# A change to a kernel

A Trainium2 kernel in raw Bass. Each change is traced through the code before it is run; then its result is given, and at the end why.

## The inputs

From the reference program:

~~~python
kernel_name = 'mk_decoder_postln_d2_seqx_r8_9ed643'
~~~

The reference program's inputs, by name, type and shape:

~~~text
x: float32 [4, 512, 128]
ctx_1024: float32 [4, 77, 128]
mask_BxSxS2_ik1: int32 [4, 512, 77]
L0_attn_w_in: float32 [128, 384]
L0_attn_b_in: float32 [384]
L0_attn_w_conv: float32 [384, 1, 3]
L0_attn_b_conv: float32 [384]
L0_attn_w1: float32 [3, 64]
L0_attn_b1: float32 [64]
L0_attn_w2: float32 [64, 64]
L0_attn_b2: float32 [64]
L0_attn_w3: float32 [64, 128]
L0_attn_filt_bias: float32 [128]
L0_attn_w_out: float32 [128, 128]
L0_attn_b_out: float32 [128]
L0_xattn_gamma: float32 [128]
L0_xattn_beta: float32 [128]
L0_ffn_w1: float32 [512, 128]
L0_ffn_b1: float32 [512]
L0_ffn_w2: float32 [128, 512]
L0_ffn_b2: float32 [128]
L1_attn_W_in: float32 [128, 512]
L1_attn_W_delta: float32 [256, 256]
L1_attn_b_delta: float32 [256]
L1_attn_W_B: float32 [256, 16]
L1_attn_W_C: float32 [256, 16]
L1_attn_A_log: float32 [256, 16]
L1_attn_D_param: float32 [256]
L1_attn_W_out: float32 [256, 128]
L1_xattn_Wq: float32 [128, 16, 64]
L1_xattn_Wk: float32 [128, 16, 64]
L1_xattn_Wv: float32 [128, 16, 64]
L1_xattn_Wo: float32 [16, 64, 128]
L1_xattn_bo: float32 [128]
L1_xattn_gq: float32 [64]
L1_xattn_gk: float32 [64]
L1_ffn_w_q: float32 [2048, 128]
L1_ffn_keys: float32 [8, 32, 2, 128]
L1_ffn_expert_down: float32 [1024, 128]
L1_ffn_expert_up: float32 [1024, 128]
L1_ffn_norm_w: float32 [128]
~~~

## The kernel

This version passes the check below. Parts that the changes do not touch are left out, as marked.

~~~python
from contextlib import ExitStack
import numpy as np
import concourse.bass as bass
from concourse import mybir
ALU = mybir.AluOpType
ACT = mybir.ActivationFunctionType
AX = mybir.AxisListType
F32 = mybir.dt.float32
BF16 = mybir.dt.bfloat16
I32 = mybir.dt.int32
P = 128
MASKED = -9000000000000000.0
ROUND = 12582912.0
def spread(ap, axis, n):
    dims = [list(d) for d in ap.ap]
    dims.insert(axis, [0, n])
    return bass.AP(ap.tensor, ap.offset, dims)
class Signals:
    def __init__(self, eng, step=None):
        self.eng, self.step, self.steps, self.seen = eng, step, 0, {}
    def next(self, sem, n=1):
        key = sem.name if hasattr(sem, "name") else str(sem)
        self.seen[key] = self.seen.get(key, 0) + n
        self.eng.wait_ge(sem, self.seen[key])
    def link(self, instruction):
        self.steps += 1
        instruction.then_inc(self.step, 1)
        self.eng.wait_ge(self.step, self.steps)
def decoder(nc, x, ctx_1024, mask_BxSxS2_ik1, L0_attn_w_in, L0_attn_b_in, L0_attn_w_conv,
# ... lines 30 to 36 left out
    B, S, D = x.shape
    C = ctx_1024.shape[1]
    NB = S // P
    FW = L0_attn_w2.shape[0]
    F = L0_ffn_w1.shape[0]
    FK = F // P
    DI = L1_attn_W_delta.shape[0]
    DJ = DI // P
    NS = L1_attn_W_B.shape[1]
    H, E = L1_xattn_Wq.shape[1:]
    HP = H * E // P
    PH, NK = L1_ffn_keys.shape[:2]
    NE = L1_ffn_expert_down.shape[0]
    EB = NE // P
    TOP = 8
    CANDIDATES = [(0, 1, 8), (1, 4, 4), (4, 8, 1)]
    NC = sum((i1 - i0) * nj for i0, i1, nj in CANDIDATES)
    LANES = 2
    LAG = 0
    WB = 5
    GB = 3
    POOL_LANE = 0
    PE_PAIRS = ()
    PE_HEADS = tuple(h + a for h in PE_PAIRS for a in range(2))
    ACT_HEADS = (4, 7)
    SLACK = -2.0 ** -20
    assert D == P and DJ == 2 and NE == NK * NK and 3 * 2 * NS <= P and F <= 512
    h_pad = nc.dram_tensor("h_pad", (3 * P,), F32, kind="Internal").ap()
    with ExitStack() as ctx:
        def sb(name, shape, dt=F32):
            return ctx.enter_context(nc.sbuf_tensor(name, shape, dt))
        def sem(name):
            return ctx.enter_context(nc.semaphore(name))
        def lanes(make, name, *a):
            return [make(f"{name}{s}", *a) for s in range(LANES)]
        PS = [ctx.enter_context(nc.psum_tensor(f"ps{s}", [P, 4, 512], F32)) for s in range(LANES)]
        ident = sb("ident", [P, P])
        ident_bf = sb("ident_bf", [P, P], BF16)
        ones = sb("ones", [P, P])
        pair_pick = sb("pair_pick", [P, HP, H])
        minus_half = sb("minus_half", [P, 64])
        row_pick = sb("row_pick", [96, 2 * NS, P], BF16)
        key_pick = sb("key_pick", [P, NK, NK])
        w_in = sb("w_in", [P, 2, P])
        conv_w = sb("conv_w", [P, 3, 3])
        conv_b = sb("conv_b", [P, 3])
        in_b = sb("in_b", [P, 3])
        f_w1 = sb("f_w1", [3, FW])
        f_b1 = sb("f_b1", [FW, 1])
# ... lines 86 to 130 left out
        X = lanes(sb, "x", [P, NB, P])
        R = lanes(sb, "r", [P, NB, P])
        R2 = lanes(sb, "r2", [P, NB, P])
        XT = lanes(sb, "xT", [P, S])
        CT = lanes(sb, "c", [C, P])
        CTT = lanes(sb, "cT", [P, C])
        MK = lanes(sb, "mask", [P, NB, C], I32)
        BNS = lanes(sb, "bns", [P, NB, 6])
        MV = lanes(sb, "mv", [P, NB, 2])
        VE = lanes(sb, "ve", [P, 64])
        RS = lanes(sb, "rs", [P, 64])
        ST = lanes(sb, "st", [P, 6, NB])
        WORDS = 14300
        mem = lanes(sb, "mem", [P, WORDS])
        def carve(arena, sizes):
            at, pieces = 0, {}
            for name, (rows, shape, dt) in sizes.items():
                n = int(np.prod(shape))
                words = n if dt is not BF16 else n // 2
                piece = arena[0:rows, at:at + words]
                if dt is BF16:
                    piece = piece.bitcast(BF16)
                if len(shape) > 1:
                    axes = "abcd"[:len(shape)]
                    piece = piece.rearrange(f"p ({' '.join(axes)}) -> p {' '.join(axes)}",
                                            **dict(zip(axes[1:], shape[1:])))
                pieces[name] = piece
                at += words
            assert at <= arena.shape[1], (at, arena.shape)
            return pieces
        def per_lane(**sizes):
            made = [carve(mem[s], sizes) for s in range(LANES)]
            return [[m[name] for m in made] for name in sizes]
# ... lines 164 to 167 left out
        _, LG, LE, PT = per_lane(
# ... lines 169 to 177 left out
        _, CSB = per_lane(front=(P, (7 * DJ * S + S // 2,), F32), csb=(P, (S,), F32))
        _, dA = per_lane(front=(P, (3 * DJ * S,), F32), da=(P, (2, DJ, S), F32))
        AT, SC, MX, RD = per_lane(
            at=(C, (2, 2, S), F32), sc=(P, (GB, 2, NB, C), F32), mx=(P, (2, NB), F32), rd=(P, (GB, 2, NB), F32))
        squares_end = HP * S + S
        assert squares_end >= 4 * S + GB * (2 * NB * C + 2 * NB) + 2 * NB
        _, AQ, KT, VW = per_lane(
            front=(P, (squares_end,), F32), aq=(P, (HP, S), F32), kt=(P, (HP, C), F32), vw=(C, (H, P), F32))
        KN, KQ = per_lane(kn=(C, (H, E), F32), kq=(C, (H, E), F32))
        QSQ, = per_lane(qsq=(P, (HP, S), F32))
        _, SSQ = per_lane(front=(P, (HP * S,), F32), ssq=(H, (S,), F32))
        SIM, OS, SUMS, T8, TT, TH, WH, GT, HWT, SIMT = per_lane(
            sim=(P, (NB, 2 * PH * NK), F32), os=(P, (NB, P), F32), sums=(P, (PH, NC), F32),
            t8=(P, (2, PH, TOP), F32), tt=(P, (PH, TOP), F32), th=(P, (PH,), F32),
            wh=(P, (WB, NE), F32), gt=(P, (EB, S), F32), hwT=(P, (EB, P), F32),
            simT=(P, (2, PH // 2, P), F32))
        prep = carve(mem[0], dict(q1_w=(P, (FK, P), F32), q2_w=(P, (F,), F32), q_t=(P, (F,), F32),
                                  p_q=(P, (2 * PH, P), F32), p_keys=(P, (2, 2, P), F32),
                                  p_keysT=(P, (4, P), F32), p_down=(P, (EB, P), F32), a_v=(P, (H * E,), F32),
                                  a_vT=(P, (HP, P), F32), a_o=(P, (HP, P), F32),
                                  q1_n=(P, (FK, P), BF16), q2_n=(P, (F,), BF16),
                                  taps=(P, (2 * P,), F32)))
# ... lines 200 to 220 left out
        def column(ap):
            return ap.rearrange("(p o) -> p o", o=1)
        def row(ap):
            return ap.rearrange("(o p) -> o p", o=1)
        def down(ap, n=P):
            return bass.AP(ap.tensor, ap.offset, [[0, n], *[list(d) for d in ap.ap]])
# ... lines 227 to 272 left out
        ALL_LOADED = 16 * len(loads)
        ALL_LATE = 16 * len(late_loads)
        with nc.Block() as block:
            @block.sync
            def _(sp):
                with nc.allow_non_contiguous_dma("small vectors down the partitions"):
                    for to, of in loads[0::2]:
                        sp.dma_start(to, of).then_inc(p_load, 16)
                    for to, of in late_loads:
                        sp.dma_start(to, of).then_inc(p_late, 16)
                sp.wait_ge(p_hrow, 1)
                sp.dma_start(row(h_pad), f_row[:]).then_inc(p_toe, 16)
                sp.wait_ge(p_toe, 16)
                sp.dma_start(taps[:], bass.AP(h_pad.tensor, 0, [[1, P], [1, 2 * P]])).then_inc(p_toe, 16)
            @block.gpsimd
            def _(pool):
                w = Signals(pool, p_step_pool)
                w.link(nc.gpsimd.memset(minus_half[:], -0.5))
                w.link(nc.gpsimd.memset(ones[:], 1.0))
                w.link(nc.gpsimd.memset(ident[:], 0.0))
                w.link(nc.gpsimd.affine_select(out=ident[:], in_=ident[:], compare_op=ALU.not_equal,
                                               fill=1.0, base=0, pattern=[[-1, P]], channel_multiplier=1))
                w.link(nc.gpsimd.memset(row_pick[:], 0.0))
                for g in range(3):
                    w.link(nc.gpsimd.affine_select(
                        out=row_pick[:], in_=row_pick[:], compare_op=ALU.not_equal, fill=1.0,
                        base=-2 * NS * g, pattern=[[-1, 2 * NS], [0, P]], channel_multiplier=1))
                w.link(nc.gpsimd.memset(key_pick[:], 0.0))
                for q in range(4):
                    w.link(nc.gpsimd.affine_select(
                        out=key_pick[:], in_=key_pick[:], compare_op=ALU.not_equal, fill=1.0, base=-q * NK,
                        pattern=([[0, NK], [-1, NK]] if q % 2 else [[-1, NK], [0, NK]]), channel_multiplier=1))
                w.link(nc.gpsimd.memset(pair_pick[:], 0.0))
                for j in range(HP):
                    nc.gpsimd.memset(pair_pick[0:E, j, 2 * j:2 * j + 1], 1.0)
                    nc.gpsimd.memset(pair_pick[E:2 * E, j, 2 * j + 1:2 * j + 2], 1.0)
                w.link(nc.gpsimd.memset(f_t[:], 0.0))
                for s in range(LANES):
                    w.link(nc.gpsimd.memset(VE[s][:], 1.0))
                nc.gpsimd.memset(f_row[:], 0.0).then_inc(p_const, 1)
            @block.tensor
            def _(pe):
                w = Signals(pe)
                pe.wait_ge(p_load, ALL_LOADED)
                pe.wait_ge(p_const, 1)
                pe.matmul(PS[0][0:FW, 0, 0:1], f_w1[:], f_t[:], start=True, stop=True).then_inc(p_pe, 1)
                pe.wait_ge(p_dve, 1)
                pe.matmul(PS[0][0:FW, 0, 1:2], f_w2[:], f_h1[:], start=True, stop=True).then_inc(p_pe, 1)
                pe.wait_ge(p_dve, 2)
                pe.matmul(PS[0][0:1, 0, 128:256], f_h2[:], f_w3[:, :], start=True, stop=True).then_inc(p_pe, 1)
                pe.wait_ge(p_dve, 3)
                pe.matmul(PS[0][:, 1, 0:2], ones[:], q_abs[:], start=True, stop=True).then_inc(p_pe, 1)
                for n in range(4):
                    mm = pe.transpose(PS[0][:, 2, n * P:(n + 1) * P], p_keys[:, n // 2, n % 2, :], ident[:])
# ... lines 327 to 357 left out
            @block.scalar
            def _(act):
                w = Signals(act, p_step_act)
                with nc.allow_non_contiguous_dma("small vectors down the partitions"):
                    for to, of in loads[1::2]:
                        act.dma_start(to, of).then_inc(p_load, 16)
                act.wait_ge(p_load, ALL_LOADED)
                act.wait_ge(p_const, 1)
                for n in range(2):
                    act.wait_ge(p_step_dve, n + 1)
                    nc.scalar.activation(f_e[:], f_z[:], ACT.Tanh, scale=0.5).then_inc(p_act, 1)
                w.link(nc.scalar.activation(f_decay[:], fb_row[:], ACT.Abs))
                nc.scalar.activation(f_decay[:], f_decay[:], ACT.Exp, scale=-0.0).then_inc(p_act, 1)
                nc.scalar.activation(m_aexp[:], m_alog[:], ACT.Exp).then_inc(p_act, 1)
                act.wait_ge(p_pe, 5)
                nc.scalar.activation(p_keysT[:].rearrange("p a b -> p (a b)"), PS[0][:, 2, :], ACT.Copy)\
                    .then_inc(p_act, 1)
                act.wait_ge(p_pe, 6)
                nc.scalar.activation(p_downT[:].rearrange("p (a b) -> p a b", a=2), PS[1][:, 0:2, :], ACT.Copy)\
                    .then_inc(p_act, 1)
                act.wait_ge(p_pe, 7)
                nc.scalar.activation(p_m[:], PS[0][:, 3, :], ACT.Copy)
                act.wait_ge(p_pe, 8)
                nc.scalar.activation(q1T[:], PS[1][:, 2, :].bitcast(BF16)[:, 0:F], ACT.Copy)
                nc.scalar.activation(q2T[:].rearrange("p a b -> p (a b)"),
                                     PS[1][:, 3, :].bitcast(BF16)[:, 0:F], ACT.Copy).then_inc(p_act, 1)
                act.wait_ge(p_pe, 9)
                nc.scalar.activation(a_vT[:].rearrange("p (a b) c -> p a (b c)", a=2), PS[1][:, 0:2, :], ACT.Copy)\
                    .then_inc(p_act, 1)
                act.wait_ge(p_pe, 10)
                for a in range(2):
                    for b in range(2):
                        nc.scalar.activation(a_vo[:, 8 * b:8 * b + 8, :].rearrange("p (j a) d -> p a j d", a=2)[:, a],
                                             PS[a][:, 2 + b, :].rearrange("p (j d) -> p j d", d=P), ACT.Copy)
            @block.vector
            def _(dve):
                w = Signals(dve, p_step_dve)
                dve.wait_ge(p_load, ALL_LOADED)
                dve.wait_ge(p_const, 1)
                for n, (b, h) in enumerate([(f_b1, f_h1), (f_b2, f_h2)]):
                    dve.wait_ge(p_pe, n + 1)
                    w.link(nc.vector.tensor_tensor(f_z[:], PS[0][0:FW, 0, n:n + 1], b[:], ALU.add))
                    dve.wait_ge(p_act, n + 1)
                    nc.vector.scalar_tensor_tensor(out=h[:], in0=f_e[:], scalar=1.0, in1=f_z[:],
                                                   op0=ALU.add, op1=ALU.mult)
                    dve.drain()
                    nc.vector.tensor_scalar(h[:], h[:], 0.5, None, ALU.mult).then_inc(p_dve, 1)
                nc.vector.tensor_copy(ident_bf[:], ident[:])
                nc.vector.tensor_reduce(q_abs[:, 0:1], q1_w[:].rearrange("p a b -> p (a b)"), AX.X, ALU.add,
                                        apply_absolute_value=True)
                nc.vector.tensor_reduce(q_abs[:, 1:2], q2_w[:], AX.X, ALU.add,
                                        apply_absolute_value=True).then_inc(p_dve, 1)
                dve.wait_ge(p_pe, 3)
                dve.wait_ge(p_act, 3)
                nc.vector.tensor_tensor(f_row[:, P:2 * P], PS[0][0:1, 0, 128:256][:, ::-1],
                                        f_decay[:, ::-1], ALU.mult).then_inc(p_hrow, 1)
                dve.wait_ge(p_pe, 4)
                w.link(nc.vector.tensor_scalar(q_clip[:], PS[0][:, 1, 0:2], 1.0 / (F * D), 1e-5,
                                               ALU.mult, ALU.max))
                w.link(nc.vector.reciprocal(q_scale[:], q_clip[:]))
                nc.vector.tensor_scalar(q_deq[:], q_clip[:], 1.0 / 127.0, None, ALU.mult)
                for k, (of, to) in enumerate([(q1_w[:].rearrange("p a b -> p (a b)"),
                                               q1_n[:].rearrange("p a b -> p (a b)")), (q2_w[:], q2_n[:])]):
                    w.link(nc.vector.tensor_scalar(q_t[:], of, q_scale[:, k:k + 1], ROUND, ALU.mult, ALU.add))
                    w.link(nc.vector.tensor_scalar(q_t[:], q_t[:], -ROUND, 1.0, ALU.add, ALU.min))
                    last = nc.vector.tensor_scalar(to, q_t[:], -1.0, None, ALU.max)
                    if k == 0:
                        w.link(last)
                last.then_inc(p_dve, 1)
                w.link(nc.vector.tensor_tensor(a_g[:], a_gq[:], a_gk[:], ALU.mult))
                w.link(nc.vector.tensor_scalar(a_g[:], a_g[:], float(E) ** -0.5, None, ALU.mult))
                dve.wait_ge(p_act, 4)
                nc.vector.tensor_scalar(m_A[:], m_aexp[:], -1.0, None, ALU.mult)
                dve.wait_ge(p_toe, 32)
                nc.vector.tensor_copy(toe[:], taps[:, ::-1])
        ring_order = [(3, "keys", 0, 0)]
        for k in range(NB):
            ring_order += [(8.8 + 20 * k + h + 0.01 * (2 * half + a), "sum", k, 2 * (h + a) + half)
                           for h in PE_PAIRS for half in range(2) for a in range(2)]
            if k == 0:
                ring_order += [(10.65 + e, "in", k, e) for e in range(EB)]
            else:
                ring_order += [(9.9 + 20 * k, "out", k - 1, 0)]
            if k + 1 < NB:
                ring_order += [(17.7 + 20 * k, "keys", k + 1, 0)]
        ring_order = sorted(ring_order) + [(90, "out", NB - 1, 0)]
        RING = {entry[1:]: n for n, entry in enumerate(ring_order)}
        def ring_bank(n):
            return 2 + n % 2
        def in_turn(program):
            runs = [program(s) for s in range(LANES)]
            stage = [next(r) for r in runs]
            while any(n is not None for n in stage):
                s = min((n + LAG * s, s) for s, n in enumerate(stage) if n is not None)[1]
                stage[s] = next(runs[s], None)
        def merged(*runs):
            stage = [next(r, None) for r in runs]
            while any(n is not None for n in stage):
                n, i = min((n, i) for i, n in enumerate(stage) if n is not None)
                yield n
                stage[i] = next(runs[i], None)
        def sublayers(phases):
            def program(s):
                for n, phase in enumerate(phases):
                    for stage in phase(s):
                        yield 100 * n + stage
            return program
# ... lines 465 to 487 left out
        def pe_program(block):
            @block.tensor
            def _(pe):
                w = Signals(pe)
                def G(n, s):
                    return sg[n][s]
                def turn(s, of, bank):
                    for k in range(NB):
                        mm = pe.transpose(PS[s][:, bank, k * P:(k + 1) * P], of[:, k, :], ident[:])
                    mm.then_inc(G("turned", s), 1)
                def hyena(s):
# ... lines 499 to 502 left out
                    pe.wait_ge(G("ctx_loaded", s), 16)
                    pe.transpose(ps[:, 3, 0:C], CT[s][:], ident[0:C, 0:C]).then_inc(G("turned", s), 1)
                    yield 1
                    w.next(G("xT_ready", s))
# ... lines 507 to 601 left out
                    def broadcast(row_n, bank, ready):
                        pe.matmul(ps[:, bank, :], row_pick[:, row_n, :], BCS[s][:], start=True, stop=True)\
                            .then_inc(G(ready, s), 1)
# ... lines 605 to 632 left out
                def cross1(s):
# ... lines 634 to 637 left out
                    for j in range(2):
                        pe.matmul(ps[0:C, 1 + j, :], CTT[s][:], a_k[:, j * 512:(j + 1) * 512],
                                  start=True, stop=True).then_inc(G("k_ready", s), 1)
                    def values(n):
                        pe.matmul(ps[0:C, (3, 0)[n % 2], :], CTT[s][:],
                                  a_vo[:, 4 * n:4 * n + 4, :].rearrange("p h d -> p (h d)"), start=True, stop=True)\
                            .then_inc(G("v_ready", s), 1)
# ... lines 645 to 659 left out
                    def squares(j):
                        w.next(G("qsq_ready", s))
                        return pe.matmul(ps[0:H, 3, :], pair_pick[:, j, :], QSQ[s][:, j, :],
                                         start=(j == 0), stop=(j == HP - 1))
# ... lines 664 to 684 left out
                    def scores(j):
                        if j >= 1:
                            w.next(G("s_drained", s))
                        for k in range(NB):
                            for a in range(2):
                                mm = pe.matmul(ps[:, a, k * C:(k + 1) * C],
                                               AQ[s][a * E:(a + 1) * E, j, k * P:(k + 1) * P],
                                               KT[s][a * E:(a + 1) * E, j, :], start=True, stop=True)
                        mm.then_inc(G("s_ready", s), 1)
                    def weights_turned(j, a):
                        if a == 0:
                            w.next(G("pn_ready", s))
                        if j or a:
                            w.next(G("wT_ready", s))
                        for k in range(NB):
                            mm = pe.transpose(ps[0:C, 2, k * P:(k + 1) * P], SC[s][:, j % GB, a, k, :], ident[:])
                        mm.then_inc(G("turned", s), 1)
                    def attended(j, a):
                        return pe.matmul(ps[:, 3, :], VW[s][:, 2 * j + a, :], AT[s][:, j % 2, a, :],
                                         start=(j == 0 and a == 0), stop=(j == HP - 1 and a == 1))
# ... lines 705 to 729 left out
                def experts(s):
# ... lines 731 to 737 left out
                    for k in range(NB):
                        pe.matmul(ps[:, k, :], XT[s][:, k * P:(k + 1) * P], p_m[:], start=True, stop=True)\
                            .then_inc(G("sim_ready", s), 1)
                    def ring(*entry):
                        n = RING[entry]
                        if n >= 2:
                            pe.wait_ge(G("ring_free", s), n - 1)
                        return ring_bank(n)
                    def keys_turned(k):
                        b = ring("keys", k, 0)
                        for q in range(PH // 2):
                            mm = pe.transpose(ps[:, b, q * P:(q + 1) * P], SIM[s][:, k, q * P:(q + 1) * P], ident[:])
                        mm.then_inc(G("ring_full", s), 1)
                    def key_sums(k, h, half):
                        rows = slice(h % 2 * 2 * NK, (h % 2 + 1) * 2 * NK)
                        pe.wait_ge(G("ring_free", s), RING["keys", k, 0] + 1)
                        pe.matmul(ps[:, ring("sum", k, 2 * h + half), :], SIMT[s][rows, k % 2, h // 2, :],
                                  key_pick[rows, half * (NK // 2):(half + 1) * (NK // 2), :]
                                  .rearrange("p i j -> p (i j)"), start=True, stop=True)\
                            .then_inc(G("ring_full", s), 1)
                    def expert_inputs(e):
                        pe.matmul(ps[:, ring("in", 0, e), :], p_downT[:, e * P:(e + 1) * P], XT[s][:], start=True, stop=True)\
                            .then_inc(G("ring_full", s), 1)
                    def outputs(k):
                        w.next(G("hw_ready", s))
                        b = ring("out", k, 0)
                        for e in range(EB):
                            mm = pe.matmul(ps[:, b, 0:P], HWT[s][:, e, :], p_up[:, e, :],
                                           start=(e == 0), stop=(e == EB - 1))
                        mm.then_inc(G("ring_full", s), 1)
                    def sums():
                        for k in range(NB):
                            for h in PE_PAIRS:
                                for half in range(2):
                                    for a in range(2):
                                        yield 8.8 + 20 * k + h + 0.01 * (2 * half + a)
                                        key_sums(k, h + a, half)
                    def others():
                        for e in range(EB):
                            yield 10.65 + e
                            expert_inputs(e)
                        for k in range(NB):
                            if k + 1 < NB:
                                yield 17.7 + 20 * k
                                keys_turned(k + 1)
                            yield 9.9 + 20 * (k + 1)
                            outputs(k)
                    def weights():
                        for k in range(NB):
                            for h in range(PH):
                                yield 10.6 + 20 * k + h
                                w.next(G("wh_ready", s))
                                if h == 0 and k >= 1:
                                    pe.wait_ge(G("hw_ready", s), k)
                                for e in range(EB):
                                    mm = pe.matmul(ps[:, e // 4, (e % 4) * P:(e % 4 + 1) * P],
                                                   WH[s][:, (k * PH + h) % WB, e * P:(e + 1) * P], ident[:],
                                                   start=(h == 0 and e % 4 == 0), stop=(h == PH - 1 and e % 4 == 3),
                                                   is_transpose=True, skip_group_check=True)
                                mm.then_inc(G("wh_used", s), 1)
                    yield 3
                    w.next(G("sim_sb", s), NB)
                    keys_turned(0)
                    yield from merged(sums(), others(), weights())
                in_turn(sublayers([hyena, cross0, bitffn, scan, cross1, experts]))
        def act_program(block):
            @block.scalar
            def _(act):
                w = Signals(act, act_step)
                def G(n, s):
                    return sg[n][s]
                def copy(to, of, signal=None, **kw):
                    ins = nc.scalar.activation(to, of, ACT.Copy, **kw)
                    if signal is not None:
                        ins.then_inc(signal, 1)
                    return ins
                def turned(s, to, of, ready, **kw):
                    w.next(G("turned", s))
                    copy(to, of, G(ready, s), **kw)
# ... lines 817 to 831 left out
                def cross0(s):
                    ps = PS[s]
                    yield 0
                    turned(s, XT[s][:], ps[:, 0, :], "xT_ready")
                    yield 1
                    w.next(G("l_ready", s))
                    nc.scalar.activation(LE[s][:], LG[s][:], ACT.Exp).then_inc(G("p_ready", s), 1)
                    yield 2
                    turned(s, PT[s][:], ps[0:C, 2, :], "pT_ready")
# ... lines 841 to 854 left out
                def scan(s):
                    ps = PS[s]
                    act.wait_ge(p_late, ALL_LATE)
                    yield 0
                    turned(s, XT[s][:], ps[:, 0, :], "xT_ready")
# ... lines 860 to 918 left out
                    def exponentials(j):
                        w.next(G("l_ready", s))
                        nc.scalar.activation(SC[s][:, j % GB].rearrange("p a b c -> p (a b c)"),
                                             SC[s][:, j % GB].rearrange("p a b c -> p (a b c)"), ACT.Exp)\
                            .then_inc(G("p_ready", s), 1)
# ... lines 924 to 935 left out
                def experts(s):
# ... lines 937 to 940 left out
                    for k in range(NB):
                        w.next(G("sim_ready", s))
                        copy(SIM[s][:, k, :], ps[:, k, :], G("sim_sb", s))
                    def ring(*entry):
                        n = RING[entry]
                        act.wait_ge(G("ring_full", s), n + 1)
                        return ps[:, ring_bank(n), :]
                    def keys_turned(k):
                        of = ring("keys", k, 0)
                        nc.scalar.activation(SIMT[s][:, k % 2].rearrange("p a b -> p (a b)"), of, ACT.Copy)\
                            .then_inc(G("ring_free", s), 1)
                    def key_sums(k, h, half):
                        n = k * PH + h
                        if n >= WB:
                            act.wait_ge(G("wh_used", s), n - WB + 1)
                        of = ring("sum", k, 2 * h + half)
                        copy(WH[s][:, n % WB, half * (NE // 2):(half + 1) * (NE // 2)], of, G("ring_free", s))
                    def own_sums():
                        for k in range(NB):
                            sims = SIM[s][:, k, :].rearrange("p (h a n) -> p a h n", a=2, h=PH)
                            for h in ACT_HEADS:
                                n = k * PH + h
                                for quarter in range(4):
                                    yield 6.5 + 20 * k + h + 0.9 * quarter
                                    if n >= WB and quarter == 0:
                                        act.wait_ge(G("wh_used", s), n - WB + 1)
                                    for i in range(quarter * NK // 4, (quarter + 1) * NK // 4):
                                        ins = nc.scalar.activation(WH[s][:, n % WB, i * NK:(i + 1) * NK],
                                                                   sims[:, 1, h, :], ACT.Identity,
                                                                   bias=sims[:, 0, h, i:i + 1])
                                ins.then_inc(G("asum_ready", s), 1)
                    def expert_inputs(e):
                        of = ring("in", 0, e)
                        nc.scalar.activation(GT[s][:, e, :], of, ACT.Gelu).then_inc(G("ring_free", s), 1)
                    def outputs(k):
                        of = ring("out", k, 0)
                        copy(OS[s][:, k, :], of[:, 0:P], G("ring_free", s))
                    def sums():
                        for k in range(NB):
                            for h in PE_PAIRS:
                                for half in range(2):
                                    for a in range(2):
                                        yield 8.8 + 20 * k + h + 0.01 * (2 * half + a)
                                        key_sums(k, h + a, half)
                    def others():
                        for e in range(EB):
                            yield 10.65 + e
                            expert_inputs(e)
                        for k in range(NB):
                            if k + 1 < NB:
                                yield 17.7 + 20 * k
                                keys_turned(k + 1)
                            yield 9.9 + 20 * (k + 1)
                            outputs(k)
                    yield 3
                    keys_turned(0)
                    yield from merged(sums(), others(), own_sums())
                in_turn(sublayers([hyena, cross0, bitffn, scan, cross1, experts]))
        def dve_program(block):
            @block.vector
            def _(dve):
                w = Signals(dve, dve_step)
                def G(n, s):
                    return sg[n][s]
                def statistics(s, of, eps):
                    for k in range(NB):
                        ins = nc.vector.bn_stats(BNS[s][:, k, :], of[:, k, :])
                    w.link(ins)
                    for k in range(NB):
                        ins = nc.vector.bn_aggr(MV[s][:, k, :], BNS[s][:, k, :])
                    w.link(ins)
                    nc.vector.tensor_scalar(VE[s][:, 0:NB], MV[s][:, :, 1], eps, None, ALU.add)\
                        .then_inc(G("var_ready", s), 1)
                def normalised(s, of, to):
                    w.next(G("rstd_ready", s))
                    for k in range(NB):
                        ins = nc.vector.tensor_scalar(to[:, k, :], of[:, k, :], MV[s][:, k, 0:1],
                                                      RS[s][:, k:k + 1], ALU.subtract, ALU.mult)
                    return ins
                def residual(s, of, bias):
                    w.link(nc.vector.tensor_tensor(R[s][:], of, X[s][:], ALU.add))
                    if bias is not None:
                        w.link(nc.vector.tensor_tensor(R[s][:], R[s][:], spread(bias[:], 1, NB), ALU.add))
                    statistics(s, R[s], 1e-5)
                def new_x(s):
                    normalised(s, R[s], X[s]).then_inc(G("x_ready", s), 1)
                    w.next(G("x_ready", s))
                def bank(s, n):
                    return PS[s][:, n, :].rearrange("p (k d) -> p k d", k=NB)
                def hyena(s):
                    ps = PS[s]
                    yield 1
                    dve.wait_ge(G("x_loaded", s), 16)
                    for j, c in enumerate((0, 2)):
                        w.next(G("conv0", s))
# ... lines 1036 to 1043 left out
                    w.next(G("v1_ready", s))
                    dve.wait_ge(G("mask_loaded", s), 16)
                    nc.vector.tensor_scalar(PEN[s][:], MK[s][:], 0, MASKED, ALU.is_equal, ALU.mult)
                    yield 3
# ... lines 1048 to 1052 left out
                    yield 4
                    dve.wait_ge(p_late, ALL_LATE)
                    w.next(G("o_ready", s))
                    residual(s, bank(s, 1), b_out)
# ... lines 1057 to 1082 left out
                def mean_squares(s, source, n):
                    nc.vector.tensor_scalar(VE[s][:, 0:NB], source, 1.0 / n, 1e-6, ALU.mult, ALU.add)\
                        .then_inc(G("var_ready", s), 1)
                def quantise_scales(s, deq):
                    w.next(G("rstd_ready", s))
                    w.link(nc.vector.tensor_tensor(ST[s][:, 1, :], ST[s][:, 0, :], RS[s][:, 0:NB], ALU.mult))
                    w.link(nc.vector.tensor_scalar(ST[s][:, 1, :], ST[s][:, 1, :], 1e-5, None, ALU.max))
                    w.link(nc.vector.reciprocal(ST[s][:, 3, :], ST[s][:, 1, :]))
                    nc.vector.tensor_scalar(ST[s][:, 5, :], ST[s][:, 1, :], deq, None, ALU.mult)
                    w.link(nc.vector.tensor_scalar(ST[s][:, 3, :], ST[s][:, 3, :], 127.0, None, ALU.mult))
# ... lines 1093 to 1131 left out
                def scan(s):
# ... lines 1133 to 1158 left out
                    for j in range(DJ):
                        nc.vector.tensor_scalar(DL[s][:, j, :], ps[:, 1 + j, :], m_bdelta[:, j:j + 1], 0.0,
                                                ALU.add, ALU.max).then_inc(G("own_done", s), 1)
                    yield 2.5
                    w.next(G("own_done", s), DJ)
# ... lines 1164 to 1206 left out
                def cross1(s):
# ... lines 1208 to 1230 left out
                    def logits(j):
                        raw = ps[:, 0:2, 0:NB * C].rearrange("p a (k c) -> p a k c", c=C)
                        to = SC[s][:, j % GB]
                        w.next(G("s_ready", s))
                        nc.vector.tensor_reduce(MX[s][:], raw, AX.X, ALU.max).then_inc(G("own_done", s), 1)
                        yield 0.1
                        w.next(G("own_done", s))
# ... lines 1238 to 1247 left out
                    def probabilities(j):
                        p, rd = SC[s][:, j % GB], RD[s][:, j % GB]
                        w.next(G("p_ready", s))
                        nc.vector.tensor_reduce(rd, p, AX.X, ALU.add).then_inc(G("own_done", s), 1)
                        yield 0.1
                        w.next(G("own_done", s))
                        nc.vector.reciprocal(rd, rd).then_inc(G("own_done", s), 1)
                        yield 0.2
                        w.next(G("own_done", s))
                        nc.vector.tensor_tensor(p, p, spread(rd, 3, C), ALU.mult).then_inc(G("pn_ready", s), 1)
                    def staged(stage, steps):
                        yield stage
                        for n in steps:
                            yield stage + n
# ... lines 1262 to 1271 left out
                def experts(s):
# ... lines 1273 to 1282 left out
                    def weighted(k):
                        dve.wait_ge(G("wh_used", s), (k + 1) * PH)
                        if k >= 1:
                            dve.wait_ge(G("ring_free", s), RING["out", k - 1, 0] + 1)
                        else:
                            dve.wait_ge(G("ring_free", s), RING["in", 0, EB - 1] + 1)
                        nc.vector.tensor_tensor(
                            HWT[s], ps[:, 0:2, :].rearrange("p a (b c) -> p (a b) c", c=P),
                            GT[s][:, :, k * P:(k + 1) * P], ALU.mult).then_inc(G("hw_ready", s), 1)
                    def best_keys(k):
                        w.next(G("sim_sb", s))
                        sims = SIM[s][:, k, :].rearrange("p (h a n) -> p a h n", a=2, h=PH)
                        for a in range(2):
                            for h in range(PH):
                                ins = nc.vector.max(T8[s][:, a, h, :], sims[:, a, h, :])
                        ins.then_inc(G("own_done", s), 1)
                    def thresholds(k):
                        w.next(G("own_done", s))
                        c = 0
                        for i0, i1, nj in CANDIDATES:
                            n = (i1 - i0) * nj
                            ins = nc.vector.tensor_tensor(
                                SUMS[s][:, :, c:c + n].rearrange("p h (i j) -> p h i j", j=nj),
                                spread(T8[s][:, 0, :, i0:i1], 3, nj), spread(T8[s][:, 1, :, 0:nj], 2, i1 - i0),
                                ALU.add)
                            c += n
                        w.link(ins)
                        nc.vector.tensor_reduce(TH[s][:], T8[s][:].rearrange("p a h r -> p h a r"), AX.XY, ALU.max,
                                                apply_absolute_value=True)
                        for h in range(PH):
                            ins = nc.vector.max(TT[s][:, h, :], SUMS[s][:, h, :])
                        w.link(ins)
                        w.link(nc.vector.scalar_tensor_tensor(out=TH[s][:], in0=TH[s][:], scalar=SLACK,
                                                              in1=TT[s][:, :, TOP - 1], op0=ALU.mult, op1=ALU.add))
                        w.link(nc.vector.tensor_scalar(TH[s][:], TH[s][:], 0.0, None, ALU.max))
                    def sums():
                        for k in range(NB):
                            sims = SIM[s][:, k, :].rearrange("p (h a n) -> p a h n", a=2, h=PH)
                            for h in range(PH):
                                if h not in PE_HEADS and h not in ACT_HEADS:
                                    n = k * PH + h
                                    yield (17.95 + 20 * (k - 1) if h == 0 and k >= 1 else 10 + 20 * k + h)
                                    if n >= WB:
                                        dve.wait_ge(G("wh_used", s), n - WB + 1)
                                    nc.vector.tensor_tensor(
                                        WH[s][:, n % WB, :].rearrange("p (i j) -> p i j", i=NK),
                                        spread(sims[:, 0, h, :], 2, NK), spread(sims[:, 1, h, :], 1, NK), ALU.add)\
                                        .then_inc(G("own_done", s), 1)
                    def weights():
                        for k in range(NB):
                            for h in range(PH):
                                wh = WH[s][:, (k * PH + h) % WB, :]
                                yield 10.5 + 20 * k + h
                                if h in PE_HEADS:
                                    dve.wait_ge(G("ring_free", s), RING["sum", k, 2 * h + 1] + 1)
                                elif h in ACT_HEADS:
                                    w.next(G("asum_ready", s))
                                else:
                                    w.next(G("own_done", s))
                                nc.vector.scalar_tensor_tensor(
                                    out=wh, in0=wh, scalar=TH[s][:, h:h + 1], in1=wh,
                                    op0=ALU.is_ge, op1=ALU.mult).then_inc(G("wh_ready", s), 1)
                            if k + 1 < NB:
                                yield 17.9 + 20 * k
                                best_keys(k + 1)
                                yield 17.92 + 20 * k
                                thresholds(k + 1)
                            yield 18 + 20 * k
                            weighted(k)
# ... lines 1352 to 1356 left out
                    yield 94
                    dve.wait_ge(G("ring_free", s), RING["out", NB - 1, 0] + 1)
                    residual(s, OS[s][:], None)
                    yield 95
                    new_x(s)
                in_turn(sublayers([hyena, cross0, bitffn, scan, cross1, experts]))
        def pool_program(block):
            @block.gpsimd
            def _(pool):
                w = Signals(pool)
                def rsqrt(s, rows, n, i=0):
                    if i == 0:
                        w.next(sg["var_ready"][s])
                    nc.gpsimd.tensor_tensor(RS[s][0:rows, i * n:(i + 1) * n], VE[s][0:rows, i * n:(i + 1) * n],
                                            minus_half[0:rows, 0:n], ALU.pow)\
                        .then_inc(sg["rstd_ready"][s], 1)
# ... lines 1373 to 1402 left out
_INS = ['x', 'ctx_1024', 'mask_BxSxS2_ik1', 'L0_attn_w_in', 'L0_attn_b_in', 'L0_attn_w_conv',
# ... lines 1404 to 1410 left out
def kernel(**inputs):
# ... lines 1412 to 1417 left out
    for name in _INS:
        a = _np.ascontiguousarray(inputs[name])
        arrays[f"in_{name}_dram"] = a
        args.append(nc.dram_tensor(f"in_{name}_dram", a.shape, _mybir.dt.from_np(a.dtype), kind="ExternalInput").ap())
    args.append(nc.dram_tensor("out_0_dram", inputs["x"].shape, F32, kind="ExternalOutput").ap())
# ... lines 1423 to 1426 left out
~~~

## The check

Each version is built for the chip and then run in the instruction-level simulator with its race detector on. The run must end, and the outputs must be finite and agree with the reference within bounds. A version can fail by a data race, a semaphore race, a deadlock, NaN or inf, wrong values, a read of memory that it has not written, or a refusal by the build. The simulator fills memory that was never written with NaN and refuses most reads of bytes that still belong to an earlier tile.

## Change 1, to the kernel above

~~~diff
--- before.py
+++ after.py
@@ -56,10 +56,7 @@
     WB = 5
     GB = 3
     POOL_LANE = 0
-    PE_PAIRS = ()
-    PE_HEADS = tuple(h + a for h in PE_PAIRS for a in range(2))
     ACT_HEADS = (4, 7)
-    SLACK = -2.0 ** -20
     assert D == P and DJ == 2 and NE == NK * NK and 3 * 2 * NS <= P and F <= 512
     h_pad = nc.dram_tensor("h_pad", (3 * P,), F32, kind="Internal").ap()
     with ExitStack() as ctx:
@@ -76,7 +73,6 @@
         pair_pick = sb("pair_pick", [P, HP, H])
         minus_half = sb("minus_half", [P, 64])
         row_pick = sb("row_pick", [96, 2 * NS, P], BF16)
-        key_pick = sb("key_pick", [P, NK, NK])
         w_in = sb("w_in", [P, 2, P])
         conv_w = sb("conv_w", [P, 3, 3])
         conv_b = sb("conv_b", [P, 3])
@@ -186,11 +182,10 @@
         KN, KQ = per_lane(kn=(C, (H, E), F32), kq=(C, (H, E), F32))
         QSQ, = per_lane(qsq=(P, (HP, S), F32))
         _, SSQ = per_lane(front=(P, (HP * S,), F32), ssq=(H, (S,), F32))
-        SIM, OS, SUMS, T8, TT, TH, WH, GT, HWT, SIMT = per_lane(
+        SIM, OS, SUMS, T8, TT, TH, WH, GT, HWT = per_lane(
             sim=(P, (NB, 2 * PH * NK), F32), os=(P, (NB, P), F32), sums=(P, (PH, NC), F32),
             t8=(P, (2, PH, TOP), F32), tt=(P, (PH, TOP), F32), th=(P, (PH,), F32),
-            wh=(P, (WB, NE), F32), gt=(P, (EB, S), F32), hwT=(P, (EB, P), F32),
-            simT=(P, (2, PH // 2, P), F32))
+            wh=(P, (WB, NE), F32), gt=(P, (EB, S), F32), hwT=(P, (EB, P), F32))
         prep = carve(mem[0], dict(q1_w=(P, (FK, P), F32), q2_w=(P, (F,), F32), q_t=(P, (F,), F32),
                                   p_q=(P, (2 * PH, P), F32), p_keys=(P, (2, 2, P), F32),
                                   p_keysT=(P, (4, P), F32), p_down=(P, (EB, P), F32), a_v=(P, (H * E,), F32),
@@ -297,11 +292,6 @@
                     w.link(nc.gpsimd.affine_select(
                         out=row_pick[:], in_=row_pick[:], compare_op=ALU.not_equal, fill=1.0,
                         base=-2 * NS * g, pattern=[[-1, 2 * NS], [0, P]], channel_multiplier=1))
-                w.link(nc.gpsimd.memset(key_pick[:], 0.0))
-                for q in range(4):
-                    w.link(nc.gpsimd.affine_select(
-                        out=key_pick[:], in_=key_pick[:], compare_op=ALU.not_equal, fill=1.0, base=-q * NK,
-                        pattern=([[0, NK], [-1, NK]] if q % 2 else [[-1, NK], [0, NK]]), channel_multiplier=1))
                 w.link(nc.gpsimd.memset(pair_pick[:], 0.0))
                 for j in range(HP):
                     nc.gpsimd.memset(pair_pick[0:E, j, 2 * j:2 * j + 1], 1.0)
@@ -430,16 +420,12 @@
                 nc.vector.tensor_scalar(m_A[:], m_aexp[:], -1.0, None, ALU.mult)
                 dve.wait_ge(p_toe, 32)
                 nc.vector.tensor_copy(toe[:], taps[:, ::-1])
-        ring_order = [(3, "keys", 0, 0)]
+        ring_order = []
         for k in range(NB):
-            ring_order += [(8.8 + 20 * k + h + 0.01 * (2 * half + a), "sum", k, 2 * (h + a) + half)
-                           for h in PE_PAIRS for half in range(2) for a in range(2)]
             if k == 0:
                 ring_order += [(10.65 + e, "in", k, e) for e in range(EB)]
             else:
                 ring_order += [(9.9 + 20 * k, "out", k - 1, 0)]
-            if k + 1 < NB:
-                ring_order += [(17.7 + 20 * k, "keys", k + 1, 0)]
         ring_order = sorted(ring_order) + [(90, "out", NB - 1, 0)]
         RING = {entry[1:]: n for n, entry in enumerate(ring_order)}
         def ring_bank(n):
@@ -743,18 +729,6 @@
                         if n >= 2:
                             pe.wait_ge(G("ring_free", s), n - 1)
                         return ring_bank(n)
-                    def keys_turned(k):
-                        b = ring("keys", k, 0)
-                        for q in range(PH // 2):
-                            mm = pe.transpose(ps[:, b, q * P:(q + 1) * P], SIM[s][:, k, q * P:(q + 1) * P], ident[:])
-                        mm.then_inc(G("ring_full", s), 1)
-                    def key_sums(k, h, half):
-                        rows = slice(h % 2 * 2 * NK, (h % 2 + 1) * 2 * NK)
-                        pe.wait_ge(G("ring_free", s), RING["keys", k, 0] + 1)
-                        pe.matmul(ps[:, ring("sum", k, 2 * h + half), :], SIMT[s][rows, k % 2, h // 2, :],
-                                  key_pick[rows, half * (NK // 2):(half + 1) * (NK // 2), :]
-                                  .rearrange("p i j -> p (i j)"), start=True, stop=True)\
-                            .then_inc(G("ring_full", s), 1)
                     def expert_inputs(e):
                         pe.matmul(ps[:, ring("in", 0, e), :], p_downT[:, e * P:(e + 1) * P], XT[s][:], start=True, stop=True)\
                             .then_inc(G("ring_full", s), 1)
@@ -765,21 +739,11 @@
                             mm = pe.matmul(ps[:, b, 0:P], HWT[s][:, e, :], p_up[:, e, :],
                                            start=(e == 0), stop=(e == EB - 1))
                         mm.then_inc(G("ring_full", s), 1)
-                    def sums():
-                        for k in range(NB):
-                            for h in PE_PAIRS:
-                                for half in range(2):
-                                    for a in range(2):
-                                        yield 8.8 + 20 * k + h + 0.01 * (2 * half + a)
-                                        key_sums(k, h + a, half)
                     def others():
                         for e in range(EB):
                             yield 10.65 + e
                             expert_inputs(e)
                         for k in range(NB):
-                            if k + 1 < NB:
-                                yield 17.7 + 20 * k
-                                keys_turned(k + 1)
                             yield 9.9 + 20 * (k + 1)
                             outputs(k)
                     def weights():
@@ -797,8 +761,7 @@
                                 mm.then_inc(G("wh_used", s), 1)
                     yield 3
                     w.next(G("sim_sb", s), NB)
-                    keys_turned(0)
-                    yield from merged(sums(), others(), weights())
+                    yield from merged(others(), weights())
                 in_turn(sublayers([hyena, cross0, bitffn, scan, cross1, experts]))
         def act_program(block):
             @block.scalar
@@ -945,16 +908,6 @@
                         n = RING[entry]
                         act.wait_ge(G("ring_full", s), n + 1)
                         return ps[:, ring_bank(n), :]
-                    def keys_turned(k):
-                        of = ring("keys", k, 0)
-                        nc.scalar.activation(SIMT[s][:, k % 2].rearrange("p a b -> p (a b)"), of, ACT.Copy)\
-                            .then_inc(G("ring_free", s), 1)
-                    def key_sums(k, h, half):
-                        n = k * PH + h
-                        if n >= WB:
-                            act.wait_ge(G("wh_used", s), n - WB + 1)
-                        of = ring("sum", k, 2 * h + half)
-                        copy(WH[s][:, n % WB, half * (NE // 2):(half + 1) * (NE // 2)], of, G("ring_free", s))
                     def own_sums():
                         for k in range(NB):
                             sims = SIM[s][:, k, :].rearrange("p (h a n) -> p a h n", a=2, h=PH)
@@ -975,26 +928,16 @@
                     def outputs(k):
                         of = ring("out", k, 0)
                         copy(OS[s][:, k, :], of[:, 0:P], G("ring_free", s))
-                    def sums():
-                        for k in range(NB):
-                            for h in PE_PAIRS:
-                                for half in range(2):
-                                    for a in range(2):
-                                        yield 8.8 + 20 * k + h + 0.01 * (2 * half + a)
-                                        key_sums(k, h + a, half)
                     def others():
                         for e in range(EB):
                             yield 10.65 + e
                             expert_inputs(e)
                         for k in range(NB):
-                            if k + 1 < NB:
-                                yield 17.7 + 20 * k
-                                keys_turned(k + 1)
                             yield 9.9 + 20 * (k + 1)
                             outputs(k)
                     yield 3
-                    keys_turned(0)
-                    yield from merged(sums(), others(), own_sums())
+                    w.next(G("sim_sb", s), NB)
+                    yield from merged(others(), own_sums())
                 in_turn(sublayers([hyena, cross0, bitffn, scan, cross1, experts]))
         def dve_program(block):
             @block.vector
@@ -1307,19 +1250,15 @@
                                 ALU.add)
                             c += n
                         w.link(ins)
-                        nc.vector.tensor_reduce(TH[s][:], T8[s][:].rearrange("p a h r -> p h a r"), AX.XY, ALU.max,
-                                                apply_absolute_value=True)
                         for h in range(PH):
                             ins = nc.vector.max(TT[s][:, h, :], SUMS[s][:, h, :])
                         w.link(ins)
-                        w.link(nc.vector.scalar_tensor_tensor(out=TH[s][:], in0=TH[s][:], scalar=SLACK,
-                                                              in1=TT[s][:, :, TOP - 1], op0=ALU.mult, op1=ALU.add))
-                        w.link(nc.vector.tensor_scalar(TH[s][:], TH[s][:], 0.0, None, ALU.max))
+                        w.link(nc.vector.tensor_scalar(TH[s][:], TT[s][:, :, TOP - 1], 0.0, None, ALU.max))
                     def sums():
                         for k in range(NB):
                             sims = SIM[s][:, k, :].rearrange("p (h a n) -> p a h n", a=2, h=PH)
                             for h in range(PH):
-                                if h not in PE_HEADS and h not in ACT_HEADS:
+                                if h not in ACT_HEADS:
                                     n = k * PH + h
                                     yield (17.95 + 20 * (k - 1) if h == 0 and k >= 1 else 10 + 20 * k + h)
                                     if n >= WB:
@@ -1333,9 +1272,7 @@
                             for h in range(PH):
                                 wh = WH[s][:, (k * PH + h) % WB, :]
                                 yield 10.5 + 20 * k + h
-                                if h in PE_HEADS:
-                                    dve.wait_ge(G("ring_free", s), RING["sum", k, 2 * h + 1] + 1)
-                                elif h in ACT_HEADS:
+                                if h in ACT_HEADS:
                                     w.next(G("asum_ready", s))
                                 else:
                                     w.next(G("own_done", s))
~~~

### Trace

**1. The diff in order.**
- Constants: `PE_PAIRS`, `PE_HEADS` and `SLACK` go.
- SBUF: `key_pick` goes. `SIMT`, the last piece of the experts carve, goes.
- Pool setup: the memset and four `affine_select`s on `key_pick` go.
- `ring_order`: the "keys" and "sum" entries go. Banks 2 and 3 stay the ring, with `ring_full` and `ring_free`.
- PE experts: `keys_turned`, `key_sums` and `sums` go. `w.next(G("sim_sb", s), NB)` stays.
- ACT experts: the same three go. `w.next(G("sim_sb", s), NB)` is added.
- DVE `thresholds`: the |T8| reduce and the slack step go, and `TH` comes from `TT` directly.
- DVE `sums` and `weights`: the `PE_HEADS` tests go.

**2. Sizes.** `NE == NK * NK` and the two-bank view of `weighted` give NE = 1024, NK = 32, EB = 8. One `sim` row fills a 512-word bank, so 2·PH·32 = 512 and PH = 8. The four sim banks and the 512-wide XT give NB = 4. With `PE_PAIRS = ()`, every "sum" entry and every `key_sums` call was already absent, and both `sums()` on PE and ACT yielded nothing. `SIMT` had no reader in the printed lines except `key_sums`, and neither did `key_pick` outside its own Pool setup.

**3. Carve offsets.** Does any piece move? `SIMT` was last, so sim (2048), os (512), sums (8·24 = 192), t8 (128), tt (64), th (8), wh (5120), gt (4096) and hwT (1024) keep their places. They total 13192 words, below 14300. Space only shrinks.

**4. Pool constants.** `w.link` counts its own steps, and `p_step_pool` is incremented only by those links in the printed code. The five removed links remove both the increments and their waits. The next link, the `pair_pick` memset, writes a different tensor from `row_pick`. `p_const` still arrives from the final memset. Nothing is left waiting for a higher count.

**5. Ring numbering.** Now in0..in7 take n = 0..7 and out0..out3 take n = 8..11 (sorted keys 10.65..17.65, 29.9, 49.9, 69.9, then 90). PE and ACT `others()` issue in0..in7, then out0..out3, in that same order; the last out is issued at 89.9, after everything else in the ring. First trips: in0 goes to bank 2 and in1 to bank 3 with no ring wait. in2 (n = 2) waits `ring_free >= 1`, which is the read of in0, the previous user of bank 2. Middle: out0 (n = 8, bank 2) waits for 7, so in6 was read. Last: out3 (n = 11, bank 3) waits for 10, so out1 (n = 9) was read. ACT waits `ring_full >= n + 1`: 1, 9 and 12 for these. Totals are 12 increments on each side. The counts match.

**6. Banks 2 and 3 at entry.** Could in0 or in1 overwrite sim data in banks 2 and 3 while ACT still copies it? Each `copy(SIM...)` increments `sim_sb`, and PE waits for NB = 4 before `merged(others(), weights())`. All four banks have been read by then. That also frees banks 0 and 1 for the turned weights and rules out a bank collision there.

**7. ACT reading its own SIM.** `own_sums` reads `sims[:, 1, h, :]` and a bias column that ACT wrote itself. Formerly `ring_full >= 1` covered this through PE. The removal would expose a same-engine read after write, and the Trainium skill's VectorE page records that a ScalarE accumulator output used as the next op's `scale` operand is read stale. The new `w.next(G("sim_sb", s), NB)` waits for value 4, attached to the copies themselves, before any such read. The copies were issued before `yield 3` on the same queue, so the wait can be met. ACT shows no other `sim_sb` wait that would make the count 8; lines 937-940 are left out and unchanged.

**8. Arena reuse.** ACT may now start WH slot 4 (words 7048 to 8072 in the carve) earlier than before, and this overlaps cross1's areas. Can PE still be reading them? `sim_sb = 4` follows `sim_ready`, which comes from PE matmuls issued after its cross1 work, and the Trainium skill's TensorE page states that MATMULs complete in program order. GT writes follow `ring_full >= 1`, later still. The earlier start stays ordered.

**9. Progress.** ACT order: h4 quarter 0 at 10.5 (n = 4, no wait), in0 at 10.65, h4's remaining quarters among in1 and in2, then h7 at 13.5 with `wh_used >= 3`. PE gives that third increment at 12.6, before in2 at 12.65. Its needs are `wh_ready` from DVE stage 12.5, whose sums n = 0..2 need no slot. For k = 1, n = 12 waits 8 (PE stage 17.6), and n = 15 waits 11 (PE stage 32.6). PE at 30.6 waits `hw_ready >= 1`; `weighted(0)` needs `wh_used >= 8` and `ring_free >= 8`, both supplied by stage 17.65. At k = 3, n = 28 waits 24 and n = 31 waits 27, supplied at 57.6 and 72.6 against ACT's 70.5 and 73.5. No cycle appears, in either lane order.

**10. DVE waits through RING.** `weighted(0)` waits for `RING["in",0,7] + 1 = 8`, so all GT is present. `weighted(1)` waits for 9, meaning out0 was finished by PE and HWT may be rewritten. The final residual waits for 12, exactly ACT's total. OS is complete.

**11. Thresholds chain.** `w.link(ins)` covers SUMS, with earlier chunks completing before the last on the FIFO queue. The eight `max` ops write TT, a link follows, then `tensor_scalar(TH, TT[:, :, 7], 0.0, None, max)` on matching [P, 8] shapes, linked again before TH serves as a scalar. The reduce removed had no other consumer. The rewriting of TH for k + 1 stays behind the earlier heads' reads, later than before. The call's own printed lines are all present.

**12. Does losing the slack drop the eighth expert?** The test is `wh >= TH`. On DVE heads, wh is the fp32 sum of the same two SIM values that SUMS added, so it equals the threshold bit for bit. On heads 4 and 7, ACT computes `Identity` with scale 1 and the bias column. The Trainium skill's ScalarE page gives the affine as one fused step with a single rounding, so x·1 + b rounds as the DVE add does. Identity itself carries a generation budget of 1 ULP there, a small residual doubt; a linear segment is normally exact to rounding. The slack mattered for sums through a PE matmul, and no head uses that. Membership stays the same apart from that doubt.

**13. own_done order.** With `PE_HEADS` empty the branches taken are identical: heads 4 and 7 use `asum_ready`, the other six `own_done`. The counts are unchanged.

**14. Weighing.** The riskiest new access is ACT's early read of SIM in `own_sums`, closed by the added `w.next(G("sim_sb", s), NB)`. The ring renumbering closes on counts of 12. The remaining risk is a one-ULP miss of equality on heads 4 and 7, or an unseen use of a removed name. The forecast is that the version passes.

Verdict before the run: it passes the check (chance of passing: 94 in 100).

### Result

The version passed the check. It also gave the right result on a Trainium2 chip.

## Why change 1 passed

A near version failed with a data race:

~~~text
RaceCondition: Single-core race (core 0)
READ(mem0) without proper synchronization with prior op WRITE(mem0) which is Activation instruction #258, but this READ is only synchronized with Activation instructions through #257.
Prior Instruction I-2474 : ACT Activation wait:S[sim_ready0]>=1 out=[dt.float32@mem0_set:[[14300, 128], [1, 512]]] in=[dt.float32@ps0_set:[[2048, 128], [1, 512]], 0, 1, 0] func=ActivationFunctionType.Copy  update:S[sim_sb0]++1
Current Instruction I-2489 : ACT Activation out=[dt.float32@mem0_set+7048:[[14300, 128], [1, 32]]] in=[dt.float32@mem0_set+288:[[14300, 128], [1, 32]], dt.float32@mem0_set+256:[[14300, 128], [1, 1]], 1, 0] func=ActivationFunctionType.Identity 
~~~

From that version to this one:

~~~diff
--- before.py
+++ after.py
@@ -937,4 +937,5 @@
                             outputs(k)
                     yield 3
+                    w.next(G("sim_sb", s), NB)
                     yield from merged(others(), own_sums())
                 in_turn(sublayers([hyena, cross0, bitffn, scan, cross1, experts]))
~~~

The easiest place to break was ScalarE reading `SIM` that it had written itself. The old `keys_turned(0)` on ACT waited for `ring_full >= 1`. PE gave that increment only after its own `w.next(G("sim_sb", s), NB)`, so it also proved that the four `SIM` copies had completed. The change removes that path and puts `w.next(G("sim_sb", s), NB)` on ACT before `merged(others(), own_sums())`.

The near version differs only by lacking this line. Its message pairs I-2474, the first copy into `SIM`, which waits on `sim_ready0` >= 1 and increments `sim_sb0`, with I-2489, an `Identity`. That reader takes words 288 to 319 and the bias at word 256 of `mem0`: head 4, k = 0, halves `a = 1` and `a = 0`. It writes at word 7048, `WH` slot 4. Both are Activation instructions, and no wait lay between them that covered instruction #258.

The deciding rule is in the message: issue order on one engine does not synchronise a read with the earlier write. The Trainium skill measures stale reads of this kind for a ScalarE accumulator output used as `scale`. The near version on a chip: not run.

The trace in hindsight. The forecast was right. Step 7 decided it: it named the lost `ring_full` cover, the same-engine read and the added wait. The message confirms the 7048 of step 8. Step 8 considers only PE's cross1 work; reads of that area by other engines rest on left-out lines. Step 7 also leans on unprinted lines of ACT's `experts`; the body of `thresholds`, which step 11 reads, is printed in full. The pass settles the simulator side of the deadlock question in step 9 and the arena question in step 8. The right chip result shows that the one-ULP doubt of step 12 did no visible harm on the inputs run.

To carry over. When a handshake through another engine is removed, check whether it also proved completion of an engine's own earlier writes. If that engine reads them back, it needs another wait that covers those writes, such as its own wait on the semaphore its writes increment, or an explicit drain.
